# Keeping the gate branch and the first residual in the projection PSUM banks

A Trainium2 kernel in raw Bass, reviewed for correctness before it was run.

## The reference

~~~python
import numpy as np
import jax
import jax.numpy as jnp
def _softmax(x, axis=-1):
    return jax.nn.softmax(x, axis=axis)
def _gelu(x):
    return jax.nn.gelu(x, approximate=True)
def _silu(x):
    return jax.nn.silu(x)
def _sigmoid(x):
    return jax.nn.sigmoid(x)
def _layernorm(x, axis=-1, eps=1e-05):
    m = jnp.mean(x, axis=axis, keepdims=True)
    v = jnp.var(x, axis=axis, keepdims=True)
    return (x - m) / jnp.sqrt(v + eps)
def _scatter_add(tgt, idx, src, axis=0):
    return tgt.at[idx].add(src)
def _segment_sum(src, seg, n):
    return jax.ops.segment_sum(src, seg, n)
kernel_name = 'mk_decoder_postln_d1_seqx_r4_d3e54d'
def setup_inputs(seed: int=0):
    np.random.seed(seed)
    _w = jnp.asarray
    def _rec_inputs():
        import jax
        import jax.numpy as jnp
        _rk = jax.random.key(seed)
        x = 0.0001212 + 1 * jax.random.normal(jax.random.fold_in(_rk, 1), (8, 256, 512), jnp.float32)
        _lenS = 256 - jax.random.randint(jax.random.fold_in(_rk, 7), (8,), 0, max(1, 256 // 4) + 1, jnp.int32)
        _lenS2 = 256 - jax.random.randint(jax.random.fold_in(_rk, 8), (8,), 0, max(1, 256 // 4) + 1, jnp.int32)
        _ctx_2048P = jax.random.normal(jax.random.fold_in(_rk, 11), (8, 16, 512), jnp.float32)
        _ctx_2048c = jax.random.dirichlet(jax.random.fold_in(_rk, 511), 0.3 * jnp.ones((16,), jnp.float32), (8, 256))
        _ctx_2048t = jnp.einsum('bsk,bkd->bsd', _ctx_2048c, _ctx_2048P)
        _ctx_2048t = _ctx_2048t * jax.lax.rsqrt(jnp.mean(jnp.square(_ctx_2048t)) + 1e-12) * 0.953939
        ctx_2048 = 0.000173663 + 1.0001 * (_ctx_2048t + 0.3 * jax.random.normal(jax.random.fold_in(_rk, 611), (8, 256, 512), jnp.float32))
        return (x, ctx_2048)
    x, ctx_2048 = _rec_inputs()
    def _L0_attn_setup():
        import jax, jax.numpy as jnp
        import numpy as np
        EPS = 1e-05
        def _linear_scan(a, b):
            def combine(c1, c2):
                a1, b1 = c1
                a2, b2 = c2
                return (a2 * a1, a2 * b1 + b2)
            _, h = jax.lax.associative_scan(combine, (a, b), axis=1)
            return h
        key = jax.random.key(seed)
        ks = jax.random.split(key, 6)
        B, S, D = (4, 1024, 512)
        scale = 1.0 / np.sqrt(D)
        x = jax.random.normal(ks[0], (B, S, D), dtype=jnp.float32)
        Wi = jax.random.normal(ks[1], (D, D), dtype=jnp.float32) * scale
        Wf = jax.random.normal(ks[2], (D, D), dtype=jnp.float32) * scale
        Wg = jax.random.normal(ks[3], (D, D), dtype=jnp.float32) * scale
        w_norm = jnp.ones((D,), dtype=jnp.float32)
        Wo = jax.random.normal(ks[4], (D, D), dtype=jnp.float32) * scale
        return {'x': x, 'Wi': Wi, 'Wf': Wf, 'Wg': Wg, 'w_norm': w_norm, 'Wo': Wo}
    _L0_attn_all = _L0_attn_setup()
    _L0_attn_in = {k: v for k, v in _L0_attn_all.items() if k in ('Wi', 'Wf', 'Wg', 'w_norm', 'Wo')}
    del _L0_attn_all
    def _L0_xattn_setup():
        import jax, jax.numpy as jnp
        import numpy as np
        B_DIM, T_DIM, C_DIM = (16, 256, 512)
        def _wkv(w, u, k, v):
            Bn, Tn, Cn = k.shape
            NEG_INF = jnp.float32(-1e+38)
            def step(carry, kv_t):
                p, q, o = carry
                kt, vt = kv_t
                no = jnp.maximum(o, u + kt)
                A = jnp.exp(o - no)
                E = jnp.exp(u + kt - no)
                y = (A * p + E * vt) / (A * q + E)
                no2 = jnp.maximum(w + o, kt)
                A2 = jnp.exp(w + o - no2)
                E2 = jnp.exp(kt - no2)
                return ((A2 * p + E2 * vt, A2 * q + E2, no2), y)
            init = (jnp.zeros((Bn, Cn), k.dtype), jnp.zeros((Bn, Cn), k.dtype), jnp.full((Bn, Cn), NEG_INF, k.dtype))
            kT = jnp.moveaxis(k, 1, 0)
            vT = jnp.moveaxis(v, 1, 0)
            _, yT = jax.lax.scan(step, init, (kT, vT))
            return jnp.moveaxis(yT, 0, 1)
        key = jax.random.key(seed)
        k1, k2, k3, k4 = jax.random.split(key, 4)
        w = -jnp.exp(jax.random.normal(k1, (C_DIM,), jnp.float32))
        u = jax.random.normal(k2, (C_DIM,), jnp.float32)
        k = jax.random.normal(k3, (B_DIM, T_DIM, C_DIM), jnp.float32)
        v = jax.random.normal(k4, (B_DIM, T_DIM, C_DIM), jnp.float32)
        return {'B': B_DIM, 'T': T_DIM, 'C': C_DIM, 'w': w, 'u': u, 'k': k, 'v': v}
    _L0_xattn_all = _L0_xattn_setup()
    _L0_xattn_in = {k: v for k, v in _L0_xattn_all.items() if k in ('w', 'u')}
    del _L0_xattn_all
    def _L0_ffn_setup():
        import jax, jax.numpy as jnp
        import numpy as np
        QMAX = 127.0
        EPS = 1e-08
        def _quant_dequant(v, axis):
            scale = jnp.max(jnp.abs(v), axis=axis, keepdims=True) / QMAX
            scale = jnp.maximum(scale, EPS)
            q = jnp.clip(jnp.round(v / scale), -QMAX, QMAX)
            return q * scale
        def _ste(v, axis):
            return v + jax.lax.stop_gradient(_quant_dequant(v, axis) - v)
        key = jax.random.key(seed)
        k1, k2, k3 = jax.random.split(key, 3)
        H, I = (512, 1408)
        x = jax.random.normal(k1, (4, 512, H), dtype=jnp.float32)
        w_gate_up = jax.random.normal(k2, (2 * I, H), dtype=jnp.float32) * H ** (-0.5)
        w_down = jax.random.normal(k3, (H, I), dtype=jnp.float32) * I ** (-0.5)
        return {'x': x, 'w_gate_up': w_gate_up, 'w_down': w_down}
    _L0_ffn_all = _L0_ffn_setup()
    _L0_ffn_in = {k: v for k, v in _L0_ffn_all.items() if k in ('w_gate_up', 'w_down')}
    del _L0_ffn_all
    return {'x': x, 'ctx_2048': ctx_2048, 'L0_attn_Wi': _L0_attn_in['Wi'], 'L0_attn_Wf': _L0_attn_in['Wf'], 'L0_attn_Wg': _L0_attn_in['Wg'], 'L0_attn_w_norm': _L0_attn_in['w_norm'], 'L0_attn_Wo': _L0_attn_in['Wo'], 'L0_xattn_w': _L0_xattn_in['w'], 'L0_xattn_u': _L0_xattn_in['u'], 'L0_ffn_w_gate_up': _L0_ffn_in['w_gate_up'], 'L0_ffn_w_down': _L0_ffn_in['w_down']}
def reference(x, ctx_2048, L0_attn_Wi, L0_attn_Wf, L0_attn_Wg, L0_attn_w_norm, L0_attn_Wo, L0_xattn_w, L0_xattn_u, L0_ffn_w_gate_up, L0_ffn_w_down):
    import jax
    import jax.numpy as jnp
    def _L0_attn_ref(x, Wi, Wf, Wg, w_norm, Wo):
        import jax, jax.numpy as jnp
        import numpy as np
        EPS = 1e-05
        def _linear_scan(a, b):
            def combine(c1, c2):
                a1, b1 = c1
                a2, b2 = c2
                return (a2 * a1, a2 * b1 + b2)
            _, h = jax.lax.associative_scan(combine, (a, b), axis=1)
            return h
        i = jnp.einsum('bsd,ed->bse', x, Wi)
        f = jnp.einsum('bsd,ed->bse', x, Wf)
        g = jnp.einsum('bsd,ed->bse', x, Wg)
        logf = jax.nn.log_sigmoid(f)
        a = jnp.exp(logf)
        b = jax.nn.silu(i) * (1.0 - a)
        h = _linear_scan(a, b)
        xg = h * (g * jax.nn.sigmoid(g))
        var = jnp.mean(jnp.square(xg), axis=-1, keepdims=True)
        y = xg * jax.lax.rsqrt(var + EPS) * w_norm
        return jnp.einsum('bse,de->bsd', y, Wo)
    def _L0_xattn_ref(B, T, C, w, u, k, v):
        import jax, jax.numpy as jnp
        import numpy as np
        B_DIM, T_DIM, C_DIM = (16, 256, 512)
        def _wkv(w, u, k, v):
            Bn, Tn, Cn = k.shape
            NEG_INF = jnp.float32(-1e+38)
            def step(carry, kv_t):
                p, q, o = carry
                kt, vt = kv_t
                no = jnp.maximum(o, u + kt)
                A = jnp.exp(o - no)
                E = jnp.exp(u + kt - no)
                y = (A * p + E * vt) / (A * q + E)
                no2 = jnp.maximum(w + o, kt)
                A2 = jnp.exp(w + o - no2)
                E2 = jnp.exp(kt - no2)
                return ((A2 * p + E2 * vt, A2 * q + E2, no2), y)
            init = (jnp.zeros((Bn, Cn), k.dtype), jnp.zeros((Bn, Cn), k.dtype), jnp.full((Bn, Cn), NEG_INF, k.dtype))
            kT = jnp.moveaxis(k, 1, 0)
            vT = jnp.moveaxis(v, 1, 0)
            _, yT = jax.lax.scan(step, init, (kT, vT))
            return jnp.moveaxis(yT, 0, 1)
        return _wkv(w, u, k, v)
    def _L0_ffn_ref(x, w_gate_up, w_down):
        import jax, jax.numpy as jnp
        import numpy as np
        QMAX = 127.0
        EPS = 1e-08
        def _quant_dequant(v, axis):
            scale = jnp.max(jnp.abs(v), axis=axis, keepdims=True) / QMAX
            scale = jnp.maximum(scale, EPS)
            q = jnp.clip(jnp.round(v / scale), -QMAX, QMAX)
            return q * scale
        def _ste(v, axis):
            return v + jax.lax.stop_gradient(_quant_dequant(v, axis) - v)
        I = w_down.shape[1]
        xq = _ste(x, axis=-1)
        w1q = _ste(w_gate_up, axis=-1)
        gate_up = jnp.einsum('bsh,oh->bso', xq, w1q)
        gate, up = (gate_up[..., :I], gate_up[..., I:])
        h = jax.nn.silu(gate) * up
        hq = _ste(h, axis=-1)
        w2q = _ste(w_down, axis=-1)
        return jnp.einsum('bsi,oi->bso', hq, w2q)
    x = _layernorm(x + _L0_attn_ref(x, L0_attn_Wi, L0_attn_Wf, L0_attn_Wg, L0_attn_w_norm, L0_attn_Wo), axis=-1)
    x = _layernorm(x + _L0_xattn_ref(8, 256, 512, L0_xattn_w, L0_xattn_u, x, ctx_2048), axis=-1)
    x = _layernorm(x + _L0_ffn_ref(x, L0_ffn_w_gate_up, L0_ffn_w_down), axis=-1)
    return x
_drawn_inputs = setup_inputs
def setup_inputs(seed=0):
    import zlib
    import numpy as np
    out = dict(_drawn_inputs(seed))
    spreads = {'L0_attn_w_norm': (1.0, 0.2)}
    factors = {}
    for name, (base, spread) in spreads.items():
        noise = np.random.default_rng([zlib.crc32(name.encode()), seed]).standard_normal(out[name].shape)
        drawn = base * np.exp(spread * noise) if base else spread * noise
        out[name] = jnp.asarray(drawn.astype(out[name].dtype))
    for name, factor in factors.items():
        out[name] = (out[name] * factor).astype(out[name].dtype)
    return out
~~~

## The kernel before

This version passed the check below.

Parts that the change does not touch are left out, as marked.

~~~python
import concourse.bass as bass
from concourse import mybir
from contextlib import ExitStack
F32 = mybir.dt.float32
F32R = mybir.dt.float32r
F16 = mybir.dt.float16
BF16 = mybir.dt.bfloat16
ALU = mybir.AluOpType
ACT = mybir.ActivationFunctionType
AX = mybir.AxisListType
P = 128
BATCHES, T, D, I = 8, 256, 512, 1408
DB = D // P
TB = T // P
IB = I // P
TILES = BATCHES * TB
EPS = 1e-5
QMAX = 127.0
QEPS = 1e-8
HALF = 1536.0
ROUND = float(3 * 2 ** 22 + 0x6600)
CHUNKS = [(0, 512), (512, 512), (1024, I - 1024)]
NC = len(CHUNKS)
PARTS = [(0, (IB + 1) // 2), ((IB + 1) // 2, IB // 2)]
UP_LOADS = 2 * IB // 2
LOADS = UP_LOADS + DB
RING = 3
ROWS = 2 * IB + DB
SPREADS = [(0, 12, 6), (12, 2 * IB, UP_LOADS), (2 * IB, ROWS, LOADS)]
PROJ = 6
def decoder_layer(nc, xT, x, cT, wfT, wiT, wgT, w_norm, woT, w, u, w_gate_up, w_down, out,
                  scratch):
    ctx = ExitStack()
    with ctx:
        def sb(name, shape, dt=F32):
            return ctx.enter_context(nc.sbuf_tensor(name, shape, dt))
        def sem(name):
            return ctx.enter_context(nc.semaphore(name))
        def wait(eng, s, value):
            if not isinstance(value, int) or value > 0:
# ... lines 41 to 67 left out
        scale_rows = sb("scale_rows", [P, ROWS * P])
        forget = sb("forget", [P, DB, T])
        x_high = sb("x_high", [P, DB, T], F32R)
        x_low = sb("x_low", [P, DB, T], F32R)
        x_sb = sb("x_sb", [P, TB, D])
        inp = sb("inp", [P, DB, T])
        gate = sb("gate", [P, DB, T])
        xg_high = sb("xg_high", [P, DB, T], F32R)
        xg_low = sb("xg_low", [P, DB, T], F32R)
        sq = gate
        z1 = inp[:, :, :].rearrange("p (t a) c -> p t (a c)", t=TB)
        msq = sb("msq", [P, TB])
        rms = sb("rms", [P, TB])
        stats1 = sb("stats1", [P, TB, 6])
        mv1 = sb("mv1", [P, TB, 2])
        ve1 = sb("ve1", [P, TB])
        rstd1 = sb("rstd1", [P, TB])
        x1 = sb("x1", [P, TB, D])
        c_sb = sb("c_sb", [P, DB, T])
        q_state = sb("q_state", [P, DB * T + 1])
# ... lines 88 to 112 left out
        z3 = sb("z3", [P, 2, D])
        stats3 = sb("stats3", [P, 6])
        mv3 = sb("mv3", [P, 2, 2])
        ve3 = sb("ve3", [P, 2])
        rstd3 = sb("rstd3", [P, 2])
        y3 = z3
        proj_ps = ctx.enter_context(nc.psum_tensor("proj_ps", [P, 2, 512], F32))
        turn_ps = ctx.enter_context(nc.psum_tensor("turn_ps", [P, 1024], F32))
        slot_ps = ctx.enter_context(nc.psum_tensor("slot_ps", [P, 2, 1024], F32))
        turn_feat = turn_ps[:, :].rearrange("p (c t) -> p c t", c=DB)
        turn_tok = turn_ps[:, :].rearrange("p (b d) -> p b d", b=TB)
        turn_16 = turn_ps[:, 0:512].bitcast(F16).rearrange("p (c t) -> p c t", c=DB)
        sumsq_ps = turn_ps[:, 512:512 + TB]
        def slot_16(s, n):
            return slot_ps[:, s, 0:n // 2].bitcast(F16)
        def part_16(s, part):
            n = PARTS[part][1] * P
            return slot_ps[:, s, part * 512:part * 512 + n // 2].bitcast(F16)
        def half_of(state, h, shift):
            n = DB // 2 * T
            return state[:, h * n + shift:(h + 1) * n + shift]
        def blocks(t, h):
            return t[:, h * (DB // 2):(h + 1) * (DB // 2), :]
        def flat_half(t, h):
            return blocks(t, h).rearrange("p c t -> p (c t)")
        def low_halves(ap):
            return ap.bitcast(F16)[:, 0::2]
        def flat(t):
            return t[:, :, :].rearrange("p c t -> p (c t)")
        def load_rows_of(q):
# ... lines 143 to 150 left out
        OUT_PROJ = 3
# ... lines 152 to 176 left out
        rows_kept = sem("rows_kept")
        scales_stored = [sem(f"scales_stored{k}") for k in range(len(SPREADS))]
        scales_spread = [sem(f"scales_spread{k}") for k in range(len(SPREADS))]
        xT_loaded = sem("xT_loaded")
        x_loaded = sem("x_loaded")
        x_high_ready = sem("x_high_ready")
        x_low_ready = sem("x_low_ready")
        proj_done = sem("proj_done")
        proj_read = sem("proj_read")
        forget_ready = sem("forget_ready")
        inp_ready = sem("inp_ready")
        forget_cut = sem("forget_cut")
        h_ready = sem("h_ready")
        xg_ready = sem("xg_ready")
        xg_high_ready = sem("xg_high_ready")
        xg_low_ready = sem("xg_low_ready")
        sq_ready = sem("sq_ready")
        sq_pair_ready = sem("sq_pair_ready")
        sq_sum_ready = sem("sq_sum_ready")
        sumsq_done = sem("sumsq_done")
        msq_ready = sem("msq_ready")
        rms_ready = sem("rms_ready")
# ... lines 199 to 260 left out
        def _(sp):
            def load_xT(b):
                wait(sp, h_ready, b)
                sp.dma_start(forget[:, :, :], xT[b]).then_inc(xT_loaded, 16)
            def load_x(b):
                wait(sp, z1_ready, b * TB)
                sp.dma_start(x_sb[:, :, :], x[b]).then_inc(x_loaded, 16)
            def load_half(k):
# ... lines 269 to 359 left out
        def _(pe):
# ... lines 361 to 367 left out
            def project(b, k):
                m, half = k // 2, k % 2
                if k == 0:
                    pe.wait_ge(x_high_ready, b + 1)
                    pe.wait_ge(x_low_ready, b + 1)
                if isinstance(b, int) and b == 0:
                    pe.wait_ge(half_high, 2 * m + 2)
                    if m == 0:
                        pe.wait_ge(f_low, 2)
                    else:
                        pe.wait_ge(ig_low, 2 * m)
                if k < 2:
                    wait(pe, z1_ready, b * TB - TB + k + 1)
                else:
                    pe.wait_ge(proj_read, b * PROJ + k - 1)
                for j in range(2):
                    e = slice((half * 2 + j) * P, (half * 2 + j + 1) * P)
                    last = product(proj_ps[:, k % 2, j * T:(j + 1) * T],
                                   [(proj_high[:, m, d, e], proj_low[:, m, d, e],
                                     x_high[:, d, :], x_low[:, d, :]) for d in range(DB)])
                last.then_inc(proj_done, 1)
            def sum_squares(b):
                pe.wait_ge(sq_sum_ready, b + 1)
                if isinstance(b, int) and b == 0:
                    pe.wait_ge(consts_ready, 1)
                wait(pe, z2_ready, 2 * b)
                for t in range(TB):
                    last = nc.tensor.matmul(sumsq_ps[:, t:t + 1], sq[:, 0, t * P:(t + 1) * P],
                                            ones[:, 0:1], start=True, stop=True)
                last.then_inc(sumsq_done, 1)
            def project_out(b, t):
                if isinstance(b, int) and b == 0:
                    pe.wait_ge(half_high, 2 * OUT_PROJ + 2)
                    pe.wait_ge(wo_low_ready, 2)
                pe.wait_ge(xg_high_ready, b + 1)
                pe.wait_ge(xg_low_ready, b + 1)
                pe.wait_ge(proj_read, b * PROJ + 5 + t)
                tok = slice(t * P, (t + 1) * P)
                product(proj_ps[:, t, :],
                        [(xg_high[:, e, tok], xg_low[:, e, tok], wo_high[:, e, :],
                          wo_low[:, e, :]) for e in range(DB)]).then_inc(wo_done, 1)
            def turn_keys(b, h):
                pe.wait_ge(x1_ready, b * TB + TB)
                pe.wait_ge(msq_ready, b + 1)
                wait(pe, xq_ready, b)
                for t in range(TB):
# ... lines 414 to 631 left out
            turn_hidden(15, 1, 1)
            mlp_down(15, 1)
        @block.scalar
        def _(act):
            def read_projection(b, k):
                m = k // 2
                e = slice(k % 2 * 2, k % 2 * 2 + 2)
                act.wait_ge(proj_done, b * PROJ + k + 1)
                if m == 1:
                    wait(act, x1_ready, b * TB)
                if m == 2:
                    wait(act, sumsq_done, b)
                src = proj_ps[:, k % 2, :].rearrange("p (e t) -> p e t", e=2)
                dst = (forget, inp, gate)[m]
                if m == 0:
                    nc.scalar.activation(dst[:, e, :], src, ACT.Tanh, bias=zero_bias[:, :],
                                         scale=0.5).then_inc(proj_read, 1)
                else:
                    nc.scalar.activation(dst[:, e, :], src, ACT.Silu,
                                         bias=zero_bias[:, :]).then_inc(proj_read, 1)
            def forget_gate(b):
                act.wait_ge(proj_read, b * PROJ + 2)
                nc.scalar.activation(forget[:, :, :], forget[:, :, :], ACT.Identity,
                                     bias=gate_bias[:, :], scale=0.5).then_inc(forget_ready, 1)
            def split_x(b):
                act.wait_ge(xT_loaded, b * 16 + 16)
                wait(act, proj_done, b * PROJ)
                nc.scalar.activation(x_high[:, :, :], forget[:, :, :], ACT.Identity,
                                     bias=zero_bias[:, :]).then_inc(x_high_ready, 1)
            def split_states(b):
                act.wait_ge(xg_ready, b + 1)
                wait(act, wo_done, b * TB)
                nc.scalar.activation(xg_high[:, :, :], inp[:, :, :], ACT.Identity,
                                     bias=zero_bias[:, :]).then_inc(xg_high_ready, 1)
            def split_half(k):
                m, half = k
                act.wait_ge(half_loaded[k], 16)
                if m == OUT_PROJ:
                    act.wait_ge(cols_loaded, 48)
                    for j in range(2):
                        e = 2 * half + j
                        last = nc.scalar.activation(wo_high[:, e, :], staging[k][:, j, :],
                                                    ACT.Identity, bias=zero_bias[:, :],
                                                    scale=w_norm_col[:, e:e + 1])
                else:
                    last = nc.scalar.activation(proj_high[:, m, 2 * half:2 * half + 2, :],
                                                staging[k], ACT.Identity, bias=zero_bias[:, :])
                last.then_inc(half_high, 1)
            def square(b):
                act.wait_ge(xg_ready, b + 1)
                nc.scalar.activation(sq[:, :, :], inp[:, :, :], ACT.Square,
                                     bias=zero_bias[:, :]).then_inc(sq_ready, 1)
            def exp_past(b, h):
                act.wait_ge(k_turned, 2 * b + h + 1)
                wait(act, y_ready, 2 * b)
                if isinstance(b, int) and b == 0:
                    act.wait_ge(ig_low, 4)
                    act.wait_ge(biases_ready, 2)
                for c in range(2 * h, 2 * h + 2):
                    last = nc.scalar.activation(e_past[:, c, :], turn_feat[:, c, :], ACT.Exp,
                                                bias=past_bias[:, c:c + 1])
                last.then_inc(e_past_ready, 1)
            def exp_now(b, h):
# ... lines 695 to 703 left out
            def logarithm(b, h):
                act.wait_ge(den_ready, 2 * b + h + 1)
                act.wait_ge(ev_now_ready, 2 * b + h + 1)
                nc.scalar.activation(blocks(rec, h), blocks(den, h), ACT.Ln,
                                     bias=zero_bias[:, :]).then_inc(ln_ready, 1)
            def reciprocal(b, h):
                act.wait_ge(ln_ready, 2 * b + h + 1)
                nc.scalar.activation(blocks(rec, h), blocks(rec, h), ACT.Exp,
                                     bias=zero_bias[:, :], scale=-1.0).then_inc(rec_ready, 1)
            def round_2(b, par, t):
                act.wait_ge(x2_inv_ready, b + 1)
# ... lines 715 to 717 left out
            def read_inputs(b, par):
                act.wait_ge(xq_turned, b + 1)
                wait(act, mlp_done, (b - 1) * TB * NC)
                nc.scalar.activation(xqT[:, par, :, :], turn_16, ACT.Identity,
                                     bias=half_bias[:, :]).then_inc(xq_ready, 1)
            def silu(b, par, t, chunks=range(NC)):
                n = b * TB + t
# ... lines 725 to 736 left out
            def read_hidden(n, t, part):
# ... lines 738 to 740 left out
                nc.scalar.activation(
                    hqT[:, first:first + count, :].rearrange("p i t -> p (i t)"),
                    part_16((t + 1 + NC) % 2, part), ACT.Identity,
                    bias=half_bias[:, :]).then_inc(hq_ready, 1)
            def keep_rows(q):
                act.wait_ge(rows_turned, q + 1)
# ... lines 747 to 753 left out
                nc.scalar.activation(dst, src, ACT.Identity,
                                     bias=half_bias[:, :]).then_inc(rows_kept, 1)
            def decay():
                act.wait_ge(cols_loaded, 48)
                nc.scalar.activation(decay_col[:, :], w_col[:, :], ACT.Exp,
                                     bias=zero_bias[:, :]).then_inc(decay_col_ready, 1)
            def exp_tables():
                nc.scalar.preload_act_table_set("natural_log_exp_and_others")
            def silu_tables():
                nc.scalar.preload_act_table_set("silu_and_others")
            def iteration(b, par):
# ... lines 765 to 787 left out
                round_hidden(n, 0, 0)
                logarithm(b + 1, 1)
                round_hidden(n, 0, 1)
                reciprocal(b + 1, 1)
                silu_tables()
                silu(b, par, 1, [0])
                read_projection(b + 2, 4)
                read_projection(b + 2, 5)
                split_states(b + 2)
                square(b + 2)
                silu(b, par, 1, [1])
                read_hidden(n, 0, 0)
                read_hidden(n, 0, 1)
                silu(b, par, 1, [2])
                round_2(b + 1, 1 - par, 0)
                round_2(b + 1, 1 - par, 1)
                read_inputs(b + 1, 1 - par)
            act.wait_ge(consts_ready, 1)
            split_half((0, 0))
# ... lines 807 to 818 left out
            read_projection(0, 2)
            read_projection(0, 3)
            split_half((OUT_PROJ, 0))
            keep_rows(2)
            split_half((OUT_PROJ, 1))
            read_projection(0, 4)
            read_projection(0, 5)
            keep_rows(3)
            split_states(0)
            square(0)
            split_x(1)
            keep_rows(4)
            exp_tables()
            decay()
            for q in range(5, 7):
                keep_rows(q)
            silu_tables()
            read_projection(1, 0)
            exp_tables()
# ... lines 838 to 849 left out
            logarithm(0, 0)
            logarithm(0, 1)
            reciprocal(0, 0)
            reciprocal(0, 1)
            silu_tables()
            read_projection(1, 4)
            read_projection(1, 5)
            keep_rows(9)
            split_states(1)
            square(1)
            keep_rows(10)
            split_x(2)
            for q in range(11, 13):
                keep_rows(q)
            read_projection(2, 0)
            keep_rows(13)
            round_2(0, 0, 0)
            round_2(0, 0, 1)
            keep_rows(14)
# ... lines 869 to 882 left out
            logarithm(1, 1)
            reciprocal(1, 0)
            reciprocal(1, 1)
            silu_tables()
            read_projection(2, 4)
            read_projection(2, 5)
            silu(0, 0, 0, [1])
            split_states(2)
            silu(0, 0, 0, [2])
            square(2)
            round_hidden(0, 0, 0)
            round_hidden(0, 0, 1)
            silu(0, 0, 1, [0])
            round_2(1, 1, 0)
            round_2(1, 1, 1)
            read_hidden(0, 0, 0)
            read_hidden(0, 0, 1)
            silu(0, 0, 1, [1])
            read_inputs(1, 1)
# ... lines 902 to 954 left out
        def _(pool):
            def split_x(b):
                pool.wait_ge(x_high_ready, b + 1)
                nc.gpsimd.tensor_tensor(x_low[:, :, :], forget[:, :, :],
                                        x_high[:, :, :].bitcast(F32),
                                        ALU.subtract).then_inc(x_low_ready, 1)
            def round_rows(q):
                pool.wait_ge(row_inv_ready, q + 1)
                rows, cols = load_rows_of(q)
                for a in range(cols.stop - cols.start):
                    c = cols.start + a
                    last = nc.gpsimd.tensor_scalar(rows[:, a, :], rows[:, a, :],
                                                   row_inv[:, c:c + 1], ROUND, ALU.mult, ALU.add)
                last.then_inc(rows_rounded, 1)
            def sum_blocks(b):
                pool.wait_ge(sq_ready, b + 1)
                nc.gpsimd.tensor_tensor(sq[:, 0:2, :], sq[:, 0:2, :], sq[:, 2:4, :],
                                        ALU.add).then_inc(sq_pair_ready, 1)
                pool.wait_ge(sq_pair_ready, b + 1)
                nc.gpsimd.tensor_tensor(sq[:, 0, :], sq[:, 0, :], sq[:, 1, :],
                                        ALU.add).then_inc(sq_sum_ready, 1)
            def rms_scale(b):
                pool.wait_ge(msq_ready, b + 1)
                wait(pool, z1_ready, b * TB)
                nc.gpsimd.tensor_tensor(rms[:, :], msq[:, :], minus_half[:, :],
                                        ALU.pow).then_inc(rms_ready, 1)
            def rstd_1(b):
                pool.wait_ge(ve1_ready, b + 1)
                wait(pool, x1_ready, b * TB)
                nc.gpsimd.tensor_tensor(rstd1[:, :], ve1[:, :], minus_half[:, :],
                                        ALU.pow).then_inc(rstd1_ready, 1)
            def past_values(b, h):
                pool.wait_ge(e_past_ready, 2 * b + h + 1)
                pool.wait_ge(c_loaded, b * 16 + 16)
                wait(pool, num_summed, 2 * b)
                nc.gpsimd.tensor_tensor(blocks(ev_past, h), blocks(e_past, h), blocks(c_sb, h),
                                        ALU.mult).then_inc(ev_past_ready, 1)
            def now_values(b, h):
                pool.wait_ge(e_now_ready, 2 * b + h + 1)
                pool.wait_ge(c_loaded, b * 16 + 16)
                wait(pool, xq_turned, b)
                nc.gpsimd.tensor_tensor(flat_half(num, h), flat_half(e_now, h),
                                        flat_half(c_sb, h), ALU.mult).then_inc(ev_now_ready, 1)
            def denominator(b, h):
                pool.wait_ge(q_ready, 2 * b + h + 1)
                pool.wait_ge(e_now_ready, 2 * b + h + 1)
                nc.gpsimd.tensor_tensor(half_of(q_state, h, 0), half_of(q_state, h, 0),
                                        flat_half(e_now, h), ALU.add).then_inc(den_summed, 1)
                pool.wait_ge(den_summed, 2 * b + h + 1)
                nc.gpsimd.tensor_tensor(den[:, 2 * h:2 * h + 2, 0], ones[:, 0:2], ones[:, 0:2],
                                        ALU.mult).then_inc(den_ready, 1)
            def newton(b, h):
                pool.wait_ge(rec_ready, 2 * b + h + 1)
                nc.gpsimd.tensor_tensor(blocks(den, h), blocks(den, h), blocks(rec, h),
                                        ALU.mult).then_inc(newton_ready, 1)
            def rstd_2(b):
                pool.wait_ge(ve2_ready, b + 1)
                wait(pool, x2_ready, b * TB)
                nc.gpsimd.tensor_tensor(rstd2[:, :], ve2[:, :], minus_half[:, :],
                                        ALU.pow).then_inc(rstd2_ready, 1)
            def hidden(b, t, chunks=range(NC)):
                n = b * TB + t
                for c in chunks:
                    at, width = CHUNKS[c]
                    pool.wait_ge(silu_ready, n * NC + c + 1)
                    pool.wait_ge(mlp_read, n * NC + c + 1)
                    hid = hid_buf(t)[:, at:at + width]
                    nc.gpsimd.tensor_tensor(hid, hid, gate_buf[:, at:at + width],
                                            ALU.mult).then_inc(hid_ready, 1)
            def residual_3(n, par, t):
                pool.wait_ge(down_read, n + 1)
                nc.gpsimd.tensor_tensor(z3[:, t, :], z3[:, t, :], x2[:, par, t, :],
                                        ALU.add).then_inc(z3_ready, 1)
            def rstd_3(n, t):
                pool.wait_ge(ve3_ready, n + 1)
                wait(pool, y3_ready, n - 1)
                nc.gpsimd.tensor_tensor(rstd3[:, t:t + 1], ve3[:, t:t + 1], minus_half[:, 0:1],
                                        ALU.pow).then_inc(rstd3_ready, 1)
# ... lines 1033 to 1063 left out
            nc.gpsimd.memset(p_state[:, 0:1], 0.0)
            nc.gpsimd.memset(zero_bias[:, :], 0.0).then_inc(consts_ready, 1)
            nc.gpsimd.memset(identity[:, :], 0.0).then_inc(identity_zeroed, 1)
            nc.gpsimd.wait_ge(identity_zeroed, 1)
# ... lines 1068 to 1072 left out
            nc.gpsimd.tensor_copy(identity16[:, :], identity[:, :]).then_inc(identity_ready, 1)
            pool.wait_ge(consts_ready, 1)
            round_rows(0)
            split_x(0)
# ... lines 1077 to 1159 left out
        def _(dve):
            def split_half(k):
# ... lines 1162 to 1164 left out
                if m == OUT_PROJ:
                    for j in range(2):
                        e = 2 * half + j
                        last = nc.vector.scalar_tensor_tensor(
                            wo_low[:, e, :], staging[k][:, j, :], w_norm_col[:, e:e + 1],
                            wo_high[:, e, :].bitcast(F32), ALU.mult, ALU.subtract)
                    last.then_inc(wo_low_ready, 1)
                else:
                    nc.vector.tensor_tensor(proj_low[:, m, d, :], staging[k],
                                            proj_high[:, m, d, :].bitcast(F32),
                                            ALU.subtract).then_inc(
                                                f_low if m == 0 else ig_low, 1)
            def weigh_inputs(b):
                dve.wait_ge(forget_ready, b + 1)
                dve.wait_ge(proj_read, b * PROJ + 4)
                nc.vector.scalar_tensor_tensor(flat(inp), flat(forget), 1.0, flat(inp),
                                               ALU.subtract, ALU.mult).then_inc(inp_ready, 1)
            def recurrence(b):
                dve.wait_ge(inp_ready, b + 1)
                nc.vector.memset(forget[:, :, 0:1], 0.0).then_inc(forget_cut, 1)
                dve.wait_ge(forget_cut, b + 1)
                nc.vector.tensor_tensor_scan(flat(inp), flat(forget), flat(inp), 0.0, ALU.mult,
                                             ALU.subtract).then_inc(h_ready, 1)
            def gating(b):
                dve.wait_ge(h_ready, b + 1)
                dve.wait_ge(proj_read, b * PROJ + 6)
                nc.vector.tensor_tensor(flat(inp), flat(inp), flat(gate),
                                        ALU.mult).then_inc(xg_ready, 1)
            def split_states(b):
                dve.wait_ge(xg_high_ready, b + 1)
                nc.vector.tensor_tensor(flat(xg_low), flat(inp), flat(xg_high).bitcast(F32),
                                        ALU.subtract).then_inc(xg_low_ready, 1)
            def mean_square(b):
                dve.wait_ge(sumsq_done, b + 1)
                wait(dve, rms_ready, b)
                nc.vector.tensor_scalar(msq[:, :], sumsq_ps, 1.0 / D, EPS, ALU.mult,
                                        ALU.add).then_inc(msq_ready, 1)
            def residual_1(b, t):
                dve.wait_ge(wo_done, b * TB + t + 1)
                if t == 0:
                    dve.wait_ge(rms_ready, b + 1)
                    dve.wait_ge(x_loaded, b * 16 + 16)
                nc.vector.scalar_tensor_tensor(z1[:, t, :], proj_ps[:, t, :], rms[:, t:t + 1],
                                               x_sb[:, t, :], ALU.mult,
                                               ALU.add).then_inc(z1_ready, 1)
            def layer_norm_1(b):
                for t in range(TB):
                    dve.wait_ge(z1_ready, b * TB + t + 1)
                    last = nc.vector.bn_stats(stats1[:, t, :], z1[:, t, :])
                last.then_inc(stats1_ready, 1)
                wait_apart(dve, stats1_ready, b + 1)
                for t in range(TB):
                    last = nc.vector.bn_aggr(mv1[:, t, :], stats1[:, t, :])
                last.then_inc(mv1_ready, 1)
                dve.wait_ge(mv1_ready, b + 1)
                wait(dve, rstd1_ready, b)
                nc.vector.tensor_scalar(ve1[:, :], mv1[:, :, 1], EPS, None,
                                        ALU.add).then_inc(ve1_ready, 1)
            def normalise_1(b):
                dve.wait_ge(rstd1_ready, b + 1)
                wait(dve, k_turned, 2 * b)
                if isinstance(b, int) and b == 0:
                    dve.wait_ge(ig_low, 4)
                for t in range(TB):
                    nc.vector.tensor_scalar(x1[:, t, :], z1[:, t, :], mv1[:, t, 0:1],
                                            rstd1[:, t:t + 1], ALU.subtract,
                                            ALU.mult).then_inc(x1_ready, 1)
            def sum_weights(b, h):
                if isinstance(b, int) and b == 0:
                    dve.wait_ge(decay_col_ready, 1)
                    dve.wait_ge(consts_ready, 1)
                dve.wait_ge(ev_past_ready, 2 * b + h + 1)
                for c in range(2 * h, 2 * h + 2):
                    last = nc.vector.tensor_tensor_scan(
# ... lines 1239 to 1251 left out
            def numerator(b, h):
                dve.wait_ge(p_ready, 2 * b + h + 1)
                dve.wait_ge(ev_now_ready, 2 * b + h + 1)
                nc.vector.tensor_tensor(flat_half(num, h), half_of(p_state, h, 0),
                                        flat_half(num, h), ALU.add).then_inc(num_summed, 1)
                dve.wait_ge(num_summed, 2 * b + h + 1)
                nc.vector.tensor_copy(blocks(num, h)[:, :, 0:1],
                                      blocks(c_sb, h)[:, :, 0:1]).then_inc(num_ready, 1)
            def divide(b, h):
                dve.wait_ge(rec_ready, 2 * b + h + 1)
                dve.wait_ge(num_ready, 2 * b + h + 1)
                nc.vector.tensor_tensor(flat_half(num, h), flat_half(num, h), flat_half(rec, h),
                                        ALU.mult).then_inc(y0_ready, 1)
            def refine(b, h):
                dve.wait_ge(y0_ready, 2 * b + h + 1)
                dve.wait_ge(newton_ready, 2 * b + h + 1)
                nc.vector.scalar_tensor_tensor(flat_half(num, h), half_of(q_state, h, 0), 2.0,
                                               flat_half(num, h), ALU.subtract,
                                               ALU.mult).then_inc(y_ready, 1)
            def residual_2(b, t):
                dve.wait_ge(y_turned, 2 * b + 2)
                nc.vector.tensor_tensor(z2[:, t, :], x1[:, t, :], turn_tok[:, t, :],
                                        ALU.subtract).then_inc(z2_ready, 1)
            def layer_norm_2(b):
                dve.wait_ge(z2_ready, 2 * b + 2)
# ... lines 1277 to 1287 left out
            def normalise_2(b, par):
                dve.wait_ge(rstd2_ready, b + 1)
                wait(dve, z3_ready, (b - 1) * TB)
                for t in range(TB):
                    nc.vector.tensor_scalar(x2[:, par, t, :], z2[:, t, :], mv2[:, t, 0:1],
                                            rstd2[:, t:t + 1], ALU.subtract,
                                            ALU.mult).then_inc(x2_ready, 1)
            def scale_2(b, par):
                dve.wait_ge(x2_ready, b * TB + TB)
# ... lines 1297 to 1301 left out
                nc.vector.tensor_scalar(x2_scale[:, par, :], x2_max[:, :], 1.0 / QMAX, QEPS,
                                        ALU.mult, ALU.max).then_inc(x2_scale_ready, 1)
                dve.wait_ge(x2_scale_ready, b + 1)
                nc.vector.reciprocal(x2_inv[:, :], x2_scale[:, par, :]).then_inc(x2_inv_ready, 1)
            def scale_products(b, t, chunks=range(NC)):
                n = b * TB + t
                for c in chunks:
# ... lines 1309 to 1317 left out
                    nc.vector.tensor_tensor(gate_buf[:, at:at + width], slot_ps[:, s, 0:width],
                                            scale_rows[:, at:at + width],
                                            ALU.mult).then_inc(gate_scaled, 1)
                    nc.vector.tensor_tensor(hid_buf(t)[:, at:at + width],
                                            slot_ps[:, s, 512:512 + width],
                                            scale_rows[:, I + at:I + at + width],
                                            ALU.mult).then_inc(mlp_read, 1)
            def hidden_max(b, t, c):
                n = b * TB + t
# ... lines 1327 to 1331 left out
            def hidden_scale(b, par, t):
# ... lines 1333 to 1337 left out
                nc.vector.tensor_scalar(hid_raw[:, :], hid_top[:, :], x2_scale[:, par, t:t + 1],
                                        None, ALU.mult).then_inc(hid_raw_ready, 1)
                dve.wait_ge(hid_raw_ready, n + 1)
                wait(dve, down_read, n - 1)
                nc.vector.tensor_scalar(hid_scale[:, t:t + 1], hid_raw[:, :], 1.0 / QMAX, QEPS,
                                        ALU.mult, ALU.max).then_inc(hid_scale_ready, 1)
                dve.wait_ge(hid_scale_ready, n + 1)
                nc.vector.reciprocal(hid_rec[:, :], hid_scale[:, t:t + 1]).then_inc(hid_rec_ready, 1)
                dve.wait_ge(hid_rec_ready, n + 1)
                wait(dve, hid_rounded, 2 * n - 2)
                nc.vector.tensor_scalar(hid_inv[:, t:t + 1], hid_rec[:, :],
                                        x2_scale[:, par, t:t + 1], None,
                                        ALU.mult).then_inc(hid_inv_ready, 1)
            def read_down(n, b, t):
                if isinstance(n, int) and n == 0:
# ... lines 1353 to 1356 left out
                nc.vector.scalar_tensor_tensor(z3[:, t, :], slot_ps[:, s, 0:D],
                                               hid_scale[:, t:t + 1], scale_rows[:, 2 * I:],
                                               ALU.mult, ALU.mult).then_inc(down_read, 1)
            def layer_norm_3(n, t):
                dve.wait_ge(z3_ready, n + 1)
                nc.vector.bn_stats(stats3[:, :], z3[:, t, :]).then_inc(stats3_ready, 1)
                wait_apart(dve, stats3_ready, n + 1)
                nc.vector.bn_aggr(mv3[:, t, :], stats3[:, :]).then_inc(mv3_ready, 1)
# ... lines 1365 to 1368 left out
            def normalise_3(n, t):
                dve.wait_ge(rstd3_ready, n + 1)
                nc.vector.tensor_scalar(y3[:, t, :], z3[:, t, :], mv3[:, t, 0:1],
                                        rstd3[:, t:t + 1], ALU.subtract,
                                        ALU.mult).then_inc(y3_ready, 1)
            def weigh_rows(q):
                dve.wait_ge(row_loaded[q % RING], 16 * (q // RING + 1))
# ... lines 1376 to 1379 left out
                nc.vector.tensor_scalar(row_scale[:, cols], row_max[:, cols], 1.0 / QMAX, QEPS,
                                        ALU.mult, ALU.max).then_inc(row_scale_ready, 1)
                dve.wait_ge(row_scale_ready, q + 1)
                nc.vector.reciprocal(row_inv[:, cols],
                                     row_scale[:, cols]).then_inc(row_inv_ready, 1)
            def biases():
                dve.wait_ge(cols_loaded, 48)
                nc.vector.tensor_scalar(past_bias[:, :], u_col[:, :], 0.0, -1.0, ALU.max,
                                        ALU.mult).then_inc(biases_ready, 1)
                nc.vector.tensor_scalar(now_bias[:, :], u_col[:, :], 0.0, None,
                                        ALU.min).then_inc(biases_ready, 1)
# ... lines 1391 to 1596 left out
def kernel(**inputs):
# ... lines 1598 to 1628 left out
    args = [nc.dram_tensor(f"{name}_dram", a.shape, mybir.dt.from_np(a.dtype),
                           kind="ExternalInput").ap() for name, a in arrays.items()]
    out = nc.dram_tensor("out_dram", (BATCHES, TB, P, D), F32, kind="ExternalOutput").ap()
    scratch = nc.dram_tensor("scratch_dram", (1, ROWS * P), F32, kind="Internal").ap()
# ... lines 1633 to 1636 left out
~~~

## The change

The change stops copying the gate projection into SBUF. The gate's Silu, the product with the recurrence state, and later the first residual sum are computed in place in `proj_ps`, with per-bank halves so that ACT and DVE can work on different banks. The squares are taken in the same ACT step as the high split of the states. `inp` no longer serves as `z1`, so it is free once gating is done, and the semaphore counts are adapted to four SBUF projection reads and two gate reads per batch.

~~~diff
--- before.py
+++ after.py
@@ -27,8 +27,9 @@
 RING = 3
 ROWS = 2 * IB + DB
 SPREADS = [(0, 12, 6), (12, 2 * IB, UP_LOADS), (2 * IB, ROWS, LOADS)]
 PROJ = 6
+READS = 4
 def decoder_layer(nc, xT, x, cT, wfT, wiT, wgT, w_norm, woT, w, u, w_gate_up, w_down, out,
                   scratch):
     ctx = ExitStack()
     with ctx:
@@ -74,9 +75,8 @@
         gate = sb("gate", [P, DB, T])
         xg_high = sb("xg_high", [P, DB, T], F32R)
         xg_low = sb("xg_low", [P, DB, T], F32R)
         sq = gate
-        z1 = inp[:, :, :].rearrange("p (t a) c -> p t (a c)", t=TB)
         msq = sb("msq", [P, TB])
         rms = sb("rms", [P, TB])
         stats1 = sb("stats1", [P, TB, 6])
         mv1 = sb("mv1", [P, TB, 2])
@@ -118,8 +118,9 @@
         y3 = z3
         proj_ps = ctx.enter_context(nc.psum_tensor("proj_ps", [P, 2, 512], F32))
         turn_ps = ctx.enter_context(nc.psum_tensor("turn_ps", [P, 1024], F32))
         slot_ps = ctx.enter_context(nc.psum_tensor("slot_ps", [P, 2, 1024], F32))
+        gate_feat = proj_ps[:, :, :].rearrange("p k (e t) -> p (k e) t", t=T)
         turn_feat = turn_ps[:, :].rearrange("p (c t) -> p c t", c=DB)
         turn_tok = turn_ps[:, :].rearrange("p (b d) -> p b d", b=TB)
         turn_16 = turn_ps[:, 0:512].bitcast(F16).rearrange("p (c t) -> p c t", c=DB)
         sumsq_ps = turn_ps[:, 512:512 + TB]
@@ -182,8 +183,9 @@
         x_high_ready = sem("x_high_ready")
         x_low_ready = sem("x_low_ready")
         proj_done = sem("proj_done")
         proj_read = sem("proj_read")
+        gate_ready = sem("gate_ready")
         forget_ready = sem("forget_ready")
         inp_ready = sem("inp_ready")
         forget_cut = sem("forget_cut")
         h_ready = sem("h_ready")
@@ -376,11 +378,11 @@
                         pe.wait_ge(f_low, 2)
                     else:
                         pe.wait_ge(ig_low, 2 * m)
                 if k < 2:
-                    wait(pe, z1_ready, b * TB - TB + k + 1)
+                    wait(pe, x1_ready, b * TB - TB + k + 1)
                 else:
-                    pe.wait_ge(proj_read, b * PROJ + k - 1)
+                    pe.wait_ge(proj_read, b * READS + k - 1)
                 for j in range(2):
                     e = slice((half * 2 + j) * P, (half * 2 + j + 1) * P)
                     last = product(proj_ps[:, k % 2, j * T:(j + 1) * T],
                                    [(proj_high[:, m, d, e], proj_low[:, m, d, e],
@@ -398,11 +400,11 @@
             def project_out(b, t):
                 if isinstance(b, int) and b == 0:
                     pe.wait_ge(half_high, 2 * OUT_PROJ + 2)
                     pe.wait_ge(wo_low_ready, 2)
-                pe.wait_ge(xg_high_ready, b + 1)
-                pe.wait_ge(xg_low_ready, b + 1)
-                pe.wait_ge(proj_read, b * PROJ + 5 + t)
+                pe.wait_ge(xg_high_ready, 2 * b + 2)
+                pe.wait_ge(xg_low_ready, 2 * b + 2)
+                pe.wait_ge(sq_ready, 2 * b + 2)
                 tok = slice(t * P, (t + 1) * P)
                 product(proj_ps[:, t, :],
                         [(xg_high[:, e, tok], xg_low[:, e, tok], wo_high[:, e, :],
                           wo_low[:, e, :]) for e in range(DB)]).then_inc(wo_done, 1)
@@ -637,33 +639,38 @@
                 m = k // 2
                 e = slice(k % 2 * 2, k % 2 * 2 + 2)
                 act.wait_ge(proj_done, b * PROJ + k + 1)
                 if m == 1:
-                    wait(act, x1_ready, b * TB)
-                if m == 2:
-                    wait(act, sumsq_done, b)
+                    wait(act, xg_ready, 2 * b)
                 src = proj_ps[:, k % 2, :].rearrange("p (e t) -> p e t", e=2)
-                dst = (forget, inp, gate)[m]
                 if m == 0:
-                    nc.scalar.activation(dst[:, e, :], src, ACT.Tanh, bias=zero_bias[:, :],
+                    nc.scalar.activation(forget[:, e, :], src, ACT.Tanh, bias=zero_bias[:, :],
                                          scale=0.5).then_inc(proj_read, 1)
+                elif m == 1:
+                    nc.scalar.activation(inp[:, e, :], src, ACT.Silu,
+                                         bias=zero_bias[:, :]).then_inc(proj_read, 1)
                 else:
-                    nc.scalar.activation(dst[:, e, :], src, ACT.Silu,
-                                         bias=zero_bias[:, :]).then_inc(proj_read, 1)
+                    nc.scalar.activation(src, src, ACT.Silu,
+                                         bias=zero_bias[:, :]).then_inc(gate_ready, 1)
             def forget_gate(b):
-                act.wait_ge(proj_read, b * PROJ + 2)
+                act.wait_ge(proj_read, b * READS + 2)
                 nc.scalar.activation(forget[:, :, :], forget[:, :, :], ACT.Identity,
                                      bias=gate_bias[:, :], scale=0.5).then_inc(forget_ready, 1)
             def split_x(b):
                 act.wait_ge(xT_loaded, b * 16 + 16)
                 wait(act, proj_done, b * PROJ)
                 nc.scalar.activation(x_high[:, :, :], forget[:, :, :], ACT.Identity,
                                      bias=zero_bias[:, :]).then_inc(x_high_ready, 1)
             def split_states(b):
-                act.wait_ge(xg_ready, b + 1)
-                wait(act, wo_done, b * TB)
-                nc.scalar.activation(xg_high[:, :, :], inp[:, :, :], ACT.Identity,
-                                     bias=zero_bias[:, :]).then_inc(xg_high_ready, 1)
+                for h in range(2):
+                    act.wait_ge(xg_ready, 2 * b + h + 1)
+                    if h == 0:
+                        wait(act, wo_done, b * TB)
+                        wait(act, sumsq_done, b)
+                    nc.scalar.activation(blocks(xg_high, h), blocks(gate_feat, h), ACT.Identity,
+                                         bias=zero_bias[:, :]).then_inc(xg_high_ready, 1)
+                    nc.scalar.activation(blocks(sq, h), blocks(gate_feat, h), ACT.Square,
+                                         bias=zero_bias[:, :]).then_inc(sq_ready, 1)
             def split_half(k):
                 m, half = k
                 act.wait_ge(half_loaded[k], 16)
                 if m == OUT_PROJ:
@@ -676,12 +683,8 @@
                 else:
                     last = nc.scalar.activation(proj_high[:, m, 2 * half:2 * half + 2, :],
                                                 staging[k], ACT.Identity, bias=zero_bias[:, :])
                 last.then_inc(half_high, 1)
-            def square(b):
-                act.wait_ge(xg_ready, b + 1)
-                nc.scalar.activation(sq[:, :, :], inp[:, :, :], ACT.Square,
-                                     bias=zero_bias[:, :]).then_inc(sq_ready, 1)
             def exp_past(b, h):
                 act.wait_ge(k_turned, 2 * b + h + 1)
                 wait(act, y_ready, 2 * b)
                 if isinstance(b, int) and b == 0:
@@ -793,9 +796,8 @@
                 silu(b, par, 1, [0])
                 read_projection(b + 2, 4)
                 read_projection(b + 2, 5)
                 split_states(b + 2)
-                square(b + 2)
                 silu(b, par, 1, [1])
                 read_hidden(n, 0, 0)
                 read_hidden(n, 0, 1)
                 silu(b, par, 1, [2])
@@ -824,9 +826,8 @@
             read_projection(0, 4)
             read_projection(0, 5)
             keep_rows(3)
             split_states(0)
-            square(0)
             split_x(1)
             keep_rows(4)
             exp_tables()
             decay()
@@ -855,9 +856,8 @@
             read_projection(1, 4)
             read_projection(1, 5)
             keep_rows(9)
             split_states(1)
-            square(1)
             keep_rows(10)
             split_x(2)
             for q in range(11, 13):
                 keep_rows(q)
@@ -888,9 +888,8 @@
             read_projection(2, 5)
             silu(0, 0, 0, [1])
             split_states(2)
             silu(0, 0, 0, [2])
-            square(2)
             round_hidden(0, 0, 0)
             round_hidden(0, 0, 1)
             silu(0, 0, 1, [0])
             round_2(1, 1, 0)
@@ -966,9 +965,9 @@
                     last = nc.gpsimd.tensor_scalar(rows[:, a, :], rows[:, a, :],
                                                    row_inv[:, c:c + 1], ROUND, ALU.mult, ALU.add)
                 last.then_inc(rows_rounded, 1)
             def sum_blocks(b):
-                pool.wait_ge(sq_ready, b + 1)
+                pool.wait_ge(sq_ready, 2 * b + 2)
                 nc.gpsimd.tensor_tensor(sq[:, 0:2, :], sq[:, 0:2, :], sq[:, 2:4, :],
                                         ALU.add).then_inc(sq_pair_ready, 1)
                 pool.wait_ge(sq_pair_ready, b + 1)
                 nc.gpsimd.tensor_tensor(sq[:, 0, :], sq[:, 0, :], sq[:, 1, :],
@@ -1175,9 +1174,9 @@
                                             ALU.subtract).then_inc(
                                                 f_low if m == 0 else ig_low, 1)
             def weigh_inputs(b):
                 dve.wait_ge(forget_ready, b + 1)
-                dve.wait_ge(proj_read, b * PROJ + 4)
+                dve.wait_ge(proj_read, b * READS + 4)
                 nc.vector.scalar_tensor_tensor(flat(inp), flat(forget), 1.0, flat(inp),
                                                ALU.subtract, ALU.mult).then_inc(inp_ready, 1)
             def recurrence(b):
                 dve.wait_ge(inp_ready, b + 1)
@@ -1186,15 +1185,20 @@
                 nc.vector.tensor_tensor_scan(flat(inp), flat(forget), flat(inp), 0.0, ALU.mult,
                                              ALU.subtract).then_inc(h_ready, 1)
             def gating(b):
                 dve.wait_ge(h_ready, b + 1)
-                dve.wait_ge(proj_read, b * PROJ + 6)
-                nc.vector.tensor_tensor(flat(inp), flat(inp), flat(gate),
-                                        ALU.mult).then_inc(xg_ready, 1)
+                for h in range(2):
+                    dve.wait_ge(gate_ready, 2 * b + h + 1)
+                    nc.vector.tensor_tensor(flat_half(gate_feat, h), flat_half(inp, h),
+                                            flat_half(gate_feat, h),
+                                            ALU.mult).then_inc(xg_ready, 1)
             def split_states(b):
-                dve.wait_ge(xg_high_ready, b + 1)
-                nc.vector.tensor_tensor(flat(xg_low), flat(inp), flat(xg_high).bitcast(F32),
-                                        ALU.subtract).then_inc(xg_low_ready, 1)
+                for h in range(2):
+                    dve.wait_ge(xg_high_ready, 2 * b + h + 1)
+                    dve.wait_ge(sq_ready, 2 * b + h + 1)
+                    nc.vector.tensor_tensor(flat_half(xg_low, h), flat_half(gate_feat, h),
+                                            flat_half(xg_high, h).bitcast(F32),
+                                            ALU.subtract).then_inc(xg_low_ready, 1)
             def mean_square(b):
                 dve.wait_ge(sumsq_done, b + 1)
                 wait(dve, rms_ready, b)
                 nc.vector.tensor_scalar(msq[:, :], sumsq_ps, 1.0 / D, EPS, ALU.mult,
@@ -1203,15 +1207,15 @@
                 dve.wait_ge(wo_done, b * TB + t + 1)
                 if t == 0:
                     dve.wait_ge(rms_ready, b + 1)
                     dve.wait_ge(x_loaded, b * 16 + 16)
-                nc.vector.scalar_tensor_tensor(z1[:, t, :], proj_ps[:, t, :], rms[:, t:t + 1],
+                nc.vector.scalar_tensor_tensor(proj_ps[:, t, :], proj_ps[:, t, :], rms[:, t:t + 1],
                                                x_sb[:, t, :], ALU.mult,
                                                ALU.add).then_inc(z1_ready, 1)
             def layer_norm_1(b):
                 for t in range(TB):
                     dve.wait_ge(z1_ready, b * TB + t + 1)
-                    last = nc.vector.bn_stats(stats1[:, t, :], z1[:, t, :])
+                    last = nc.vector.bn_stats(stats1[:, t, :], proj_ps[:, t, :])
                 last.then_inc(stats1_ready, 1)
                 wait_apart(dve, stats1_ready, b + 1)
                 for t in range(TB):
                     last = nc.vector.bn_aggr(mv1[:, t, :], stats1[:, t, :])
@@ -1225,9 +1229,9 @@
                 wait(dve, k_turned, 2 * b)
                 if isinstance(b, int) and b == 0:
                     dve.wait_ge(ig_low, 4)
                 for t in range(TB):
-                    nc.vector.tensor_scalar(x1[:, t, :], z1[:, t, :], mv1[:, t, 0:1],
+                    nc.vector.tensor_scalar(x1[:, t, :], proj_ps[:, t, :], mv1[:, t, 0:1],
                                             rstd1[:, t:t + 1], ALU.subtract,
                                             ALU.mult).then_inc(x1_ready, 1)
             def sum_weights(b, h):
                 if isinstance(b, int) and b == 0:
~~~

## The check

The check is the build for the chip, then a run in the instruction-level simulator with its race detector on. The run must end, and the outputs must be finite and agree with the reference within bounds. The ways it can end:

A. it passes
B. a data race: two accesses to the same memory (SBUF, PSUM or DRAM) that nothing orders, a PSUM bank conflict among them
C. a semaphore race: a wait that different increments can meet, or an increment or clear that is not ordered with a wait and can change what the wait sees
D. deadlock or hang: instructions wait on each other for ever, whether the build finds the cycle, the simulator stops, or the run times out
E. NaN or inf turns up in an output or on the way
F. wrong values: finite, but they differ from the reference by more than the check allows
G. a read of memory that was never written or still holds another tile's data, or an access out of bounds
H. the build refuses the kernel: no space, an operand or instruction that the hardware rules do not allow, or a check of the builder such as low-precision accumulation
I. the chip stops the program with an error

## The review, before the run

**Bank life of `proj_ps`.** This is the main risk, because ACT and DVE now also write the two banks in place. One batch goes as follows.
- Projections 0 to 3 are read out by ACT. `pe.wait_ge(proj_read, b * READS + k - 1)` gives 4b+1, 4b+2, 4b+3 and 4b+4 for k = 2 to 5. Each is the read of projection k-2, the last user of that bank.
- Silu for k = 4 runs in place on bank 0 after `proj_done`, while PE may write k = 5 into bank 1.
- DVE gating half h waits for `gate_ready` 2b+h+1. Half 0 uses bank 0 while ACT may be in bank 1.
- ACT's Identity and Square on bank h wait for `xg_ready` 2b+h+1.
- DVE's low split waits for both `xg_high_ready` and `sq_ready` at 2b+h+1. ACT has therefore left bank h before DVE reads it. Without the second wait, Square and the subtract would meet in one bank.
- `project_out` waits for `xg_high_ready`, `xg_low_ready` and `sq_ready`, all at 2b+2, so every reader of both banks is done.
- `residual_1` rewrites bank t after `wo_done` b·2+t+1; PE is then at most in the other bank.
- The next batch's k = 0 and 1 wait for `x1_ready` 2(b-1)+k+1, exactly the last read of bank k by `normalise_1`. The old `z1_ready` would be too early now, and it was replaced.

**Layout.** `gate_feat` merges (k e) with strides 512 and 256. Block pair h is therefore bank h, matching k = 4 and k = 5. No operand crosses a bank.

**SBUF reuse.**
- `inp`: its last reader is now gating. ACT rewrites it after `xg_ready` 2b, which covers both halves of batch b-1.
- `sq` (the old `gate`): rewritten after `sumsq_done` b, which follows Pool's sums and PE's matmuls of batch b-1.
- `xg_high`, `xg_low`: ACT waits for `wo_done` b·TB at h = 0. DVE inherits this order through `xg_high_ready`.
- `x_sb`, `rms`: still released by `z1_ready`, whose count of two per batch is unchanged.
- `forget`: unchanged, released by `h_ready`.

**Counts.** `xg_ready`, `xg_high_ready`, `xg_low_ready`, `sq_ready` and `gate_ready` each rise by two per batch. Every visible wait uses 2b+h+1, 2b+2 or 2b. Each semaphore has one engine incrementing it in order. `weigh_inputs` uses 4b+4 and `forget_gate` uses 4b+2; both are right. Removed `square` calls cover batches 0, 1, 2 and b+2 in the iteration, and `split_states` stands at each of those sites.

**Operand rules.** All ACT and DVE writes to PSUM are fp32. Each DVE instruction has one PSUM tensor input: gating takes `inp` from SBUF, the split takes `xg_high`, and the residual takes `x_sb`. The PSUM page of the Trainium skill allows ACT and DVE to read and write PSUM this way. Pool touches neither `gate_feat` nor the residual. `bn_stats` reads one 512-element bank.

**Written bits.** ACT and DVE writes leave them alone. The next PE group on each bank is a fresh product, as before, and nothing accumulates onto engine-written data.

**Numerics.** Same fp32 operations, another location.

**Least trusted place.** `wait(pe, x1_ready, b * TB - TB + k + 1)` is later than the old wait and PE is in order. A cycle needs DVE or Pool to have, between `residual_1(b-1)` and `normalise_1(b-1)`, work that depends on PE or ACT after projection 0 of batch b. For projection 0, PE must already have issued `project_out(b-1, 0)` and `sum_squares` of b-1, since the old `z1_ready` wait needed them too. `normalise_1` itself adds only `rstd1_ready`, earlier key turns and, for batch 0, DVE's own `ig_low`. At the visible start of ACT's stream, `keep_rows` up to 6 precede `read_projection(1, 0)`, which leaves room for the row ring. The full DVE and PE orders are not shown, so some risk remains. Nothing visible closes a cycle.

Chances: A 80%, B 4%, C 2%, D 8%, E 1%, F 2%, G 1%, H 2%, I 0%.

Forecast: A

## The result

The version passed the check. It also gave the right result on a Trainium2 chip.

## Which parts matter

Each of these was run through the same check:

- the change without its part at lines 641 to 683 (from `wait(act, x1_ready, b * TB)`) of the kernel before: deadlocked ("DeadlockException: Deadlock detected! / simulate(): machine quiescent with 22 timeline(s) still parked — deadlock: /   core 0 I-2621: parked on SemWait { wait: SyncWait { sync_type: semaphore, id: 144, ant_name: Some("xg_ready"), wait_mode: sem_ge_imm, wait_value: Some(1), wait_reg: None }, receive_overhead_ns: 8 }")

## Why

**What the run with a part left out shows.** That run kept ACT's old `read_projection`, `forget_gate` and `split_states`, and a `square` that is no longer called, under the new code on the other engines.

- In ACT's code order, `read_projection(0, 4)` and `read_projection(0, 5)` come before `split_states(0)`. In the old form both reads raise `proj_read`; nothing raises `gate_ready`.
- On DVE, `gating` places `dve.wait_ge(gate_ready, 2 * b + h + 1)` before the product that raises `xg_ready`.
- ACT therefore reaches `act.wait_ge(xg_ready, b + 1)` with value 1 and waits for DVE, while DVE waits for a semaphore that no instruction raises.

The message shows the first half: a wait on `xg_ready` with `wait_value: Some(1)`. That DVE stands at `gate_ready` is read from the code, since the message names no second waiter. The run decides that ACT's part and DVE's part are one handshake. It does not test the other waits one by one.

**Counts.** With gate reads moved to `gate_ready`, `proj_read` rises four times a batch, and every visible wait that stays on it was rebased to `b * READS`. Suppose PE had kept `b * PROJ + k - 1`. At b = 1, k = 2 it would wait for 7. Only 4 + 2 = 6 reads can come first, because the seventh is ACT's read of the projection that PE has not issued. That would hang (not run).

**Bank 0 or 1 between ACT and DVE.** Four steps follow each other on bank h:

- Silu in place, which raises `gate_ready`;
- DVE's product, which raises `xg_ready`;
- ACT's Identity, then its Square;
- DVE's low split, after `dve.wait_ge(sq_ready, 2 * b + h + 1)`.

Without that last wait DVE could read the bank while Square still reads it. The PSUM page of the Trainium skill counts two reads by different engines as a collision. Not run.

**PE against the readers.** `project_out` overwrites both banks after `xg_low_ready` 2b+2. DVE raises that only after it has seen `sq_ready` 2b+2, so PE's own wait on `sq_ready` restates an order that already holds.

The next batch's first two projections use `wait(pe, x1_ready, b * TB - TB + k + 1)`. For b = 1 this is 1 for bank 0 and 2 for bank 1, exactly the reads by `normalise_1(0)`. The old `z1_ready` would let PE write while `bn_stats` or `normalise_1` still needed the residual. Not run.

**SBUF.** `inp` is last read by gating, and `wait(act, xg_ready, 2 * b)` covers both halves of the batch before. `sq` is rewritten only after `sumsq_done` b, a wait that moved from the gate's Silu to the head of `split_states`, ahead of the Square. `xg_high` is guarded by `wo_done`. `xg_low` inherits that guard through `xg_high_ready`.

**Layout and operand rules.** `gate_feat` lays block pair h over bank h, so no half touches the other bank. Each changed DVE instruction has one PSUM tensor input, and those that write PSUM write fp32. ACT and DVE writes do not change the written-bits, so the next product has to begin with its own start, as it did before.

**Not settled.** Much of the engine orders is left out above, so the absence of a wider cycle rests on the pass, not on a full trace of the code. No run shows whether the change is faster.

## On a chip

The PSUM page of the Trainium skill says that two engines in one bank and quadrant at once raise an error and can return wrong data, so the order by bank has to hold under real engine timing as well as in the simulator. This version was also run on a Trainium2 chip and gave the right result. That closes the question for the run reported, and nothing shown gives its timing or repeated runs.

## The review in hindsight

The forecast was right. What decided it was walking each bank through its whole life, "One batch goes as follows", and then matching every semaphore's new rise per batch against every visible wait. That walk included the step that `x1_ready` must replace `z1_ready` because `normalise_1` is now the last reader of the bank.

One part is weaker. The review closes the later `x1_ready` wait with "Nothing visible closes a cycle", which is an absence and not a proof, and it says so. It also lists PE's wait on `sq_ready` beside the others, which is right, without noting that `xg_low_ready` 2b+2 already implies it. Neither point changes the verdict.

## What to carry to other kernels

When a value stays in a PSUM bank instead of being copied out, find the new last reader of that bank and make the next matmul wait for that reader. When an increment moves from one semaphore to another, both ends of the handshake must move together: here ACT's old half with DVE's new half deadlocked. Two readers on different engines also need an order within a bank and quadrant, because the PSUM page counts reads against reads as collisions.
